# A change to a kernel

A Trainium2 kernel in raw Bass. Each change is traced through the code before it is run; then its result is given, and at the end why.

## The inputs

From the reference program:

~~~python
kernel_name = 'mk_adj_resnorm_d1_adj_r2_1f7e69'
_drawn_inputs = setup_inputs
def setup_inputs(seed: int=0):
    np.random.seed(seed)
    _w = jnp.asarray
    def _rec_inputs():
        import jax
        import jax.numpy as jnp
        _gk = jax.random.key(seed)
        x = -0.0001071 + 1.001 * jax.random.normal(jax.random.fold_in(_gk, 1), (8, 1500, 64), jnp.float32)
        _w = (1.0 + jnp.arange(1500, dtype=jnp.float32)) ** (-0.5)
        _w = _w / _w.mean()
        _pij = jnp.clip(0.0106667 * _w[:, None] * _w[None, :], 0.0, 1.0)
        _a = jax.random.uniform(jax.random.fold_in(_gk, 2), (8, 1500, 1500)) < _pij
        _af = _a.astype(jnp.float32)
        adj = _af
        return (x, adj)
    x, adj = _rec_inputs()
    def _L0_gnn_setup():
        import jax, jax.numpy as jnp
        import numpy as np
        B, N, F = (2, 1500, 64)
        H, OUT, ATT = (4, 16, 16)
        DENSITY = 0.01
        key = jax.random.key(seed)
        ks = jax.random.split(key, 6)
        h = jax.random.normal(ks[0], (B, N, F), dtype=jnp.float32)
        a = (jax.random.uniform(ks[1], (B, N, N)) < DENSITY).astype(jnp.float32)
        glorot = lambda k, shape: jax.random.uniform(k, shape, jnp.float32, -1.0, 1.0) * jnp.sqrt(6.0 / (shape[-2] + shape[-1]))
        kernel = glorot(ks[2], (H, F, OUT))
        attention_kernel = glorot(ks[3], (H, F, ATT))
        attention_kernel_2 = glorot(ks[4], (H, F, ATT))
        bias = jax.random.normal(ks[5], (1, 1, H, OUT), dtype=jnp.float32) * 0.01
        return {'h': h, 'a': a, 'kernel': kernel, 'attention_kernel': attention_kernel, 'attention_kernel_2': attention_kernel_2, 'bias': bias}
    _L0_gnn_all = _L0_gnn_setup()
    _L0_gnn_in = {k: v for k, v in _L0_gnn_all.items() if k in ('kernel', 'attention_kernel', 'attention_kernel_2', 'bias')}
    del _L0_gnn_all
    return {'x': x, 'adj': adj, 'L0_gnn_kernel': _L0_gnn_in['kernel'], 'L0_gnn_attention_kernel': _L0_gnn_in['attention_kernel'], 'L0_gnn_attention_kernel_2': _L0_gnn_in['attention_kernel_2'], 'L0_gnn_bias': _L0_gnn_in['bias']}
def setup_inputs(seed=0):
    import zlib
    import numpy as np
    out = dict(_drawn_inputs(seed))
    spreads = {}
    factors = {'L0_gnn_bias': 7.56}
    for name, (base, spread) in spreads.items():
        noise = np.random.default_rng([zlib.crc32(name.encode()), seed]).standard_normal(out[name].shape)
        drawn = base * np.exp(spread * noise) if base else spread * noise
        out[name] = jnp.asarray(drawn.astype(out[name].dtype))
    for name, factor in factors.items():
        out[name] = (out[name] * factor).astype(out[name].dtype)
    return out
~~~

## The kernel

This version passes the check below. Parts that the changes do not touch are left out, as marked.

~~~python
from contextlib import ExitStack
import concourse.bass as bass
from concourse import mybir
F32 = mybir.dt.float32
BF16 = mybir.dt.bfloat16
I32 = mybir.dt.int32
ALU = mybir.AluOpType
ACT = mybir.ActivationFunctionType
AX_X = mybir.AxisListType.X
P = 128
B, N, F, H, D = 8, 1500, 64, 4, 16
T = 125
NT = N // T
SJ = 4
# ... lines 15 to 22 stand in the diff
GAIN = 4.0
SCALE = 0.05
EPS = 1e-5
SELF_PART = (0, 0, 1, 1, 0, 2)
OTHER_PART = (0, 1, 0, 1, 2, 0)
# ... lines 28 to 34 stand in the diff
CONSTS = 13
STACK_DMAS = 2 * H * len(SELF_PART)
XT_ROUNDS = 2
# ... lines 38 to 47 stand in the diff
            return ctx.enter_context(nc.sbuf_tensor(name, shape, dt))
        def sem(name):
            return ctx.enter_context(nc.semaphore(name))
        w_proj = sb("w_proj", [F, 2 * HF], F32)
        w_val = sb("w_val", [F, HF], F32)
        bias_rep = sb("bias_rep", [P, HF], F32)
        ident = sb("ident", [P, P], F32)
        head_sum = sb("head_sum", [P, 2 * H], F32)
        x_sb = [sb(f"x_sb{p}", [P, NT, F], F32) for p in range(2)]
        xT = sb("xT", [F, N], F32)
        proj = sb("proj", [P, N], F32)
        rest = sb("rest", [P, N], F32)
        parts = [sb(f"part{k}", [P, N], BF16) for k in range(3)]
        self_st = [sb(f"self_st{p}", [KR, H, N], BF16) for p in range(2)]
        other_st = [sb(f"other_st{p}", [KR, H, NPAD], BF16) for p in range(2)]
        vals = [sb(f"vals{p}", [P, NT, H, OW], F32) for p in range(2)]
        stage = sb("stage", [P, SJ, N], F32)
        am1 = [sb(f"am1_{k}", [P, SJ, NPAD], BF16) for k in range(2)]
        shift = sb("shift", [P, H, NT, T], BF16)
        probs = sb("probs", [P, 3, H, W], F32)
        relu_dve = sb("relu_dve", [P, 2, W], F32)
# ... lines 69 to 72 left out
        yb = sb("yb", [P, SJ, HF], F32)
        sq = sb("sq", [P, SJ, HF], F32)
        mean = sb("mean", [P, SJ], F32)
        cent = [sb(f"cent{p}", [P, NT, HF], F32) for p in range(2)]
        var = sb("var", [P, NT], F32)
        rstd = sb("rstd", [P, NT], F32)
# ... lines 79 to 82 left out
        safe = [sb(f"safe{p}", [1, 1], I32) for p in range(2)]
# ... lines 84 to 88 left out
        numer = ctx.enter_context(nc.psum_tensor("numer", [P, 512], F32))
        misc = ctx.enter_context(nc.psum_tensor("misc", [P, 512], F32))
        weights_in = sem("weights_in")
        x_in = sem("x_in")
        stage_in = [sem(f"stage_in{j}") for j in range(SJ)]
        stage_free = sem("stage_free")
        consts = sem("consts")
        misc_full = sem("misc_full")
        misc_free = sem("misc_free")
        splits = sem("splits")
        stacks_in = sem("stacks_in")
        scored = sem("scored")
        half = sem("half")
        leaky_act = sem("leaky_act")
        leaky_dve = sem("leaky_dve")
        masked = sem("masked")
        expd = sem("expd")
        pv_done = sem("pv_done")
        numer_free = sem("numer_free")
        resid = sem("resid")
        squared = sem("squared")
        epi = sem("epi")
        mean_ready = sem("mean_ready")
        centered = sem("centered")
        newton = sem("newton")
        rstd_ready = sem("rstd_ready")
        normed = sem("normed")
# ... lines 116 to 119 left out
        safe_ready = sem("safe_ready")
        big_adj_in = sem("big_adj_in")
        big_scored = sem("big_scored")
        big_read = sem("big_read")
        big_max = sem("big_max")
        big_turned = sem("big_turned")
        big_parts = sem("big_parts")
        shift_in = sem("shift_in")
        shift_zeroed = sem("shift_zeroed")
# ... lines 129 to 137 stand in the diff
                sp.dma_start(x_sb[buf][0:T, :, :],
                             x[b, :, :].rearrange("(j p) f -> p j f", p=T)).then_inc(x_in, 16)
            def load_adj(b, tile, j):
# ... lines 141 to 148 stand in the diff
                                     parts[OTHER_PART[g]][HF + h * D:HF + (h + 1) * D, :]).then_inc(stacks_in, 16)
            sp.sem_inc(shift_zeroed, 16)
            sp.sem_inc(stored[0], 16)
            sp.sem_inc(stored[1], 16)
            load_x(0, 0)
            sp.dma_start(w_proj[:, 0:HF].rearrange("f (h d) -> f h d", h=H),
                         w_self.rearrange("h f d -> f h d")).then_inc(weights_in, 16)
            sp.dma_start(w_proj[:, HF:2 * HF].rearrange("f (h d) -> f h d", h=H),
                         w_other.rearrange("h f d -> f h d")).then_inc(weights_in, 16)
            sp.dma_start(w_val[:, :].rearrange("f (h d) -> f h d", h=H),
                         w_feat.rearrange("h f d -> f h d")).then_inc(weights_in, 16)
            sp.dma_start(bias_rep[:, :],
                         bias.rearrange("a b h d -> (a b) (h d)").broadcast_to([P, HF])).then_inc(weights_in, 16)
            for j in range(SJ):
                load_adj(0, j, j)
            sp.wait_ge(splits, SPLITS - 1)
            sp.wait_ge(consts, CONSTS)
# ... lines 166 to 212 stand in the diff
            pool.sem_inc(normed, 1)
            pool.memset(ident[:, :], 0.0).then_inc(consts, 1)
            pool.memset(head_sum[:, :], 1.0).then_inc(consts, 1)
            pool.memset(shift[:, :, :, :], 0.0).then_inc(consts, 1)
            for p in range(2):
                pool.memset(vals[p][:, :, :, :], 0.0).then_inc(consts, 1)
                pool.memset(other_st[p][:, :, N:NPAD], 0.0).then_inc(consts, 1)
# ... lines 220 to 223 left out
            pool.affine_select(out=head_sum[:, :], in_=head_sum[:, :], compare_op=ALU.is_ge, fill=0.0, base=0,
                               pattern=[[-D, 2 * H]], channel_multiplier=1).then_inc(consts, 1)
# ... lines 226 to 239 left out
            def convert(buf, j):
                pool.sem_inc(gate, 1)
                pool.tensor_scalar(am1[buf][0:T, j, 0:N], stage[0:T, j, :], -1.0, 1.0,
                                   ALU.add, ALU.mult).then_inc(stage_free, 1)
            def split(done):
                pool.sem_inc(gate, 1)
                pool.tensor_scalar(parts[0][:, :], proj[:, :], 1.0, 0.0, ALU.mult, ALU.add).then_inc(splits, 1)
                pool.wait_ge(splits, done + 1)
                pool.tensor_tensor(rest[:, :], proj[:, :], parts[0][:, :], ALU.subtract).then_inc(splits, 1)
                pool.wait_ge(splits, done + 2)
                pool.sem_inc(gate, 1)
                pool.tensor_scalar(parts[1][:, :], rest[:, :], 1.0, 0.0, ALU.mult, ALU.add).then_inc(splits, 1)
                pool.wait_ge(splits, done + 3)
                pool.tensor_tensor(rest[:, :], rest[:, :], parts[1][:, :], ALU.subtract).then_inc(splits, 1)
                pool.wait_ge(splits, done + 4)
                pool.sem_inc(gate, 1)
# ... lines 256 to 294 stand in the diff
            pe.wait_ge(consts, CONSTS)
            pe.wait_ge(weights_in, 64)
            def xT_round(buf, r, n):
                pe.wait_ge(misc_free, n)
                for k in range(3):
                    j = 6 * r + 2 * k
                    m = nc.tensor.transpose(misc[:, k * T:(k + 1) * T],
                                            x_sb[buf][0:T, j:j + 2, :].rearrange("p j f -> p (j f)"),
                                            ident[0:T, 0:T])
                m.then_inc(misc_full, 1)
            def proj_round(r, n):
                pe.wait_ge(misc_free, n)
# ... lines 307 to 324 left out
            def prep_round(buf, r, n, split_done):
                if r < XT_ROUNDS:
                    xT_round(buf, r, n)
                elif r < PROJ_ROUNDS:
                    proj_round(r - XT_ROUNDS, n)
                elif r < VALS_ROUNDS:
                    vals_round(r - PROJ_ROUNDS, n)
                else:
                    norms_round(r - VALS_ROUNDS, n, split_done)
            def out_round(n):
                pe.wait_ge(misc_free, n)
                for j in range(SJ):
                    m = nc.tensor.transpose(misc[0:T, j * P:(j + 1) * P], o_sb[:, j * T:(j + 1) * T], ident[:, :])
                m.then_inc(misc_full, 1)
# ... lines 339 to 454 stand in the diff
            dve.sem_inc(big_read, 1)
            dve.sem_inc(misc_free, 1)
            dve.sem_inc(numer_free, 1)
            dve.sem_inc(pv_done, 3)
            def take(buf, r, n, flags):
                dve.wait_ge(misc_full, n)
                if r < XT_ROUNDS:
# ... lines 462 to 465 left out
                    m.then_inc(misc_free, 1)
# ... lines 467 to 475 left out
                elif r == VALS_ROUNDS:
                    nc.vector.reduce_max(norm[0:T, 0:2 * H],
                                         misc[0:T, 0:NT * 2 * H].rearrange("p (c k) -> p k c", k=2 * H),
                                         axis=AX_X).then_inc(misc_free, 1)
                elif r == VALS_ROUNDS + 1:
                    nc.vector.reduce_max(norm_t[0:2 * H, 0:1], misc[0:2 * H, 0:P], axis=AX_X).then_inc(misc_free, 1)
                else:
                    nc.vector.reduce_max(flag_f[0:1, 0:1], misc[0:1, 0:H], axis=AX_X).then_inc(flag, 1)
                    nc.vector.reduce_max(flag_f[0:1, 1:2], misc[0:1, H:2 * H], axis=AX_X).then_inc(misc_free, 1)
                    dve.wait_ge(misc_free, n + 1)
                    dve.wait_ge(flag, flags + 1)
                    nc.vector.tensor_tensor(flag_f[0:1, 2:3], flag_f[0:1, 0:1], flag_f[0:1, 1:2],
                                            ALU.mult).then_inc(flag, 1)
                    dve.wait_ge(flag, flags + 2)
                    nc.vector.tensor_scalar(flag_f[0:1, 3:4], flag_f[0:1, 2:3], 1.0 / 16, SAFE * SAFE,
# ... lines 491 to 549 stand in the diff
                                            ALU.mult).then_inc(misc_free, 1)
                elif step == 4:
                    dve.wait_ge(misc_free, misc_n + 1)
                    nc.vector.tensor_tensor(ob[0:T, :, :], ob[0:T, :, :],
# ... lines 554 to 632 stand in the diff
    import concourse.bacc as _bacc
    from concourse import mybir as _mybir
    from concourse.bass_utils import run_bass_kernel_spmd as _run
    nc = _bacc.Bacc("TRN2", target_bir_lowering=False, num_devices=1)
    arrays, args = {}, []
# ... lines 638 to 641 left out
    out = nc.dram_tensor("out", (B, N, F), F32, kind="ExternalOutput").ap()
# ... lines 643 to 645 left out
~~~

## The check

Each version is built for the chip and then run in the instruction-level simulator with its race detector on. The run must end, and the outputs must be finite and agree with the reference within bounds. A version can fail by a data race, a semaphore race, a deadlock, NaN or inf, wrong values, a read of memory that it has not written, or a refusal by the build. The simulator fills memory that was never written with NaN and refuses most reads of bytes that still belong to an earlier tile.

## Change 1, to the kernel above

~~~diff
--- before.py
+++ after.py
@@ -15,8 +15,10 @@
 W = SJ * T
 NS = NT // SJ
 NPAD = 1536
-PAIRS = 2 * NT
-QB = NS * PAIRS
+UNITS = H * NT
+UB = NS * UNITS
+BANKS = 6
+LEAD = 4
 HF = H * D
 OW = 32
 BIG = 2.0 ** 100
@@ -28,7 +30,8 @@
 KR = D * len(SELF_PART)
 SAFE = 60.0
 ROOT_STEPS = 3
-NEWTON = NS + 2 + 3 * ROOT_STEPS
+ROOT = 3 + 3 * ROOT_STEPS
+NEWTON = NS + ROOT - 1
 SPLITS = 6
 MAXIMA = NT * H
 PARTS = 7
@@ -38,10 +41,15 @@
 PROJ_ROUNDS = XT_ROUNDS + NS
 VALS_ROUNDS = PROJ_ROUNDS + 2
 PREP_ROUNDS = VALS_ROUNDS + 3
-PREP_AT = [*range(4, 4 + 2 * VALS_ROUNDS, 2), 40, 43, 46]
-OUT_AT = [PAIRS * (s + 1) + 4 for s in range(NS - 1)]
-FINISH_AFTER = (2, 6, 7, 8, 9, 10, 11, 12, 18)
 ROUNDS = PREP_ROUNDS + NS
+PREP_AT = [26, 30, 34, 38, 42, 64, 68, 78, 82, 88]
+OUT_AT = 6
+FINISH_AT = (3, 9, 13, 15, 17, 19, 21, 23, 29)
+ROOT_AT = 33
+_USES = [n for _, n in sorted([(u, n) for n, u in enumerate(PREP_AT)] + [(UNITS * k + OUT_AT, -1 - k) for k in range(NS)])]
+PREP_PLACE = [1 + _USES.index(k) for k in range(PREP_ROUNDS)]
+OUT_PLACE = [1 + _USES.index(-1 - k) for k in range(NS)]
+OUT_PLACE_LAST = [1, 2, 3]
 def gat_layer(nc, x, adj, w_feat, w_self, w_other, bias, out):
     with ExitStack() as ctx:
         def sb(name, shape, dt):
@@ -129,9 +137,16 @@
         gate = sem("gate")
         stored = [sem(f"stored{p}") for p in range(2)]
         block = ctx.enter_context(nc.Block())
-        def at(i, par, per, n):
-            return i * (2 * per) + (par * per + n)
-        NEXT = lambda i, par: 2 * i + 1 if par == 0 else (2 * i + 2) % B
+        def at(b, per, n):
+            return b * per + n
+        def use(b, n):
+            return b * ROUNDS + (PREP_ROUNDS - 1 + n)
+        def batches(eng, batch):
+            batch(0, 0, first=True)
+            with eng.Fori(0, B // 2 - 1) as i:
+                batch(2 * i + 1, 1)
+                batch(2 * i + 2, 0)
+            batch(B - 1, 1, last=True)
         @block.sync
         def _(sp):
             def load_x(b, buf):
@@ -141,8 +156,8 @@
                 sp.dma_start(stage[0:T, j, :], adj[b, tile * T:(tile + 1) * T, :]).then_inc(stage_in[j], 16)
             def stack(buf):
                 for g in range(len(SELF_PART)):
+                    rows = slice(g * D, (g + 1) * D)
                     for h in range(H):
-                        rows = slice(g * D, (g + 1) * D)
                         sp.dma_start(self_st[buf][rows, h, :],
                                      parts[SELF_PART[g]][h * D:(h + 1) * D, :]).then_inc(stacks_in, 16)
                         sp.dma_start(other_st[buf][rows, h, 0:N],
@@ -166,47 +181,55 @@
             stack(0)
             def shift_rows(k):
                 return shift[T + k:T + k + 1, :, :, :].rearrange("p h j n -> p (h j) n")
-            def large_scores(i, par):
+            def large_scores(b):
                 with sp.Fori(0, NT) as t:
-                    sp.wait_ge(big_read, at(i, par, MAXIMA, 1) + t * H)
-                    sp.dma_start(rest[0:T, :], adj[2 * i + par, bass.ts(t, T), :]).then_inc(big_adj_in, 16)
-                sp.wait_ge(big_parts, at(i, par, PARTS, PARTS))
+                    sp.wait_ge(big_read, at(b, MAXIMA, 1) + t * H)
+                    sp.dma_start(rest[0:T, :], adj[b, bass.ts(t, T), :]).then_inc(big_adj_in, 16)
+                sp.wait_ge(big_parts, at(b, PARTS, PARTS))
                 for k in range(3):
                     sp.dma_start(shift_rows(k), max_part[k][:, :]).then_inc(shift_in, 16)
-            with sp.Fori(0, B // 2) as i:
-                for par in range(2):
-                    sp.wait_ge(safe_ready, at(i, par, 1, 1))
-                    sp.sem_inc(gate, 1)
-                    small = sp.value_load(safe[par][0:1, 0:1], min_val=0, max_val=1)
+            def store(b, par):
+                sp.wait_ge(normed, at(b, 1, 2))
+                sp.dma_start(out[b, :, :].rearrange("(j p) f -> p j f", p=T),
+                             cent[par][0:T, :, :]).then_inc(stored[par], 16)
+            def batch(b, par, first=False, last=False):
+                sp.wait_ge(safe_ready, at(b, 1, 1))
+                sp.sem_inc(gate, 1)
+                small = sp.value_load(safe[par][0:1, 0:1], min_val=0, max_val=1)
+                with sp.If(small == 0):
+                    large_scores(b)
+                with sp.Else():
+                    sp.sem_inc(big_adj_in, 16 * NT)
+                    sp.sem_inc(shift_in, 16 * 3)
+                for st in range(NS):
+                    if not (last and st == NS - 1):
+                        for j in range(SJ):
+                            sp.wait_ge(stage_free, at(b, NT, st * SJ + j + SJ + 1))
+                            if st == NS - 1:
+                                load_adj(b + 1, j, j)
+                            else:
+                                load_adj(b, (st + 1) * SJ + j, j)
+                    if st == 1:
+                        if not last:
+                            sp.wait_ge(resid, at(b, NS, 1))
+                            load_x(b + 1, 1 - par)
+                            sp.wait_ge(splits, at(b, SPLITS, 2 * SPLITS - 1))
+                            stack(1 - par)
+                        if not first:
+                            store(b - 1, 1 - par)
+                if last:
+                    store(b, par)
+                else:
                     with sp.If(small == 0):
-                        large_scores(i, par)
-                    with sp.Else():
-                        sp.sem_inc(big_adj_in, 16 * NT)
-                        sp.sem_inc(shift_in, 16 * 3)
-                    sp.wait_ge(resid, at(i, par, NS, 1))
-                    load_x(NEXT(i, par), 1 - par)
-                    for st in range(NS):
-                        last = st == NS - 1
-                        for j in range(SJ):
-                            sp.wait_ge(stage_free, at(i, par, NT, st * SJ + j + SJ + 1))
-                            load_adj(NEXT(i, par) if last else 2 * i + par, j if last else (st + 1) * SJ + j, j)
-                        if st == 1:
-                            sp.wait_ge(splits, at(i, par, SPLITS, 2 * SPLITS - 1))
-                            stack(1 - par)
-                    with sp.If(small == 0):
-                        sp.wait_ge(masked, at(i, par, QB, QB + 1))
+                        sp.wait_ge(masked, at(b, UB, UB + 1))
                         sp.dma_start(shift[T:P, :, :, :].rearrange("p h j n -> p (h j) n"),
                                      zero_row[0:3, :].unsqueeze(1).broadcast_to([3, MAXIMA, T])
                                      ).then_inc(shift_zeroed, 16)
                     with sp.Else():
                         sp.sem_inc(shift_zeroed, 16)
-                    sp.wait_ge(normed, at(i, par, 1, 2))
-                    sp.dma_start(out[2 * i + par, :, :].rearrange("(j p) f -> p j f", p=T),
-                                 cent[par][0:T, :, :]).then_inc(stored[par], 16)
+            batches(sp, batch)
             for p in range(2):
                 sp.wait_ge(stored[p], 16 * (B // 2) + 16)
-            sp.wait_ge(shift_zeroed, 16 * (B + 1))
-            sp.wait_ge(stacks_in, 16 * STACK_DMAS * (B + 1))
         @block.gpsimd
         def _(pool):
             pool.sem_inc(stage_free, SJ)
@@ -256,39 +279,44 @@
                 pool.tensor_scalar(parts[2][:, :], rest[:, :], 1.0, 0.0, ALU.mult, ALU.add).then_inc(splits, 1)
                 pool.wait_ge(splits, done + 5)
                 pool.tensor_tensor(rest[:, :], proj[:, :], proj[:, :], ALU.mult).then_inc(splits, 1)
-            def center(i, par, st):
-                rows = cent[par][0:T, st * SJ:(st + 1) * SJ, :]
-                pool.wait_ge(mean_ready, at(i, par, NS, st + 1))
+            def center(b, par, st):
+                buf = par if st >= 0 else 1 - par
+                rows = cent[buf][0:T, st % NS * SJ:(st % NS + 1) * SJ, :]
+                pool.wait_ge(mean_ready, at(b, NS, st + 1))
                 if st == 0:
-                    pool.wait_ge(stored[par], 16 * i + 16)
-                pool.tensor_tensor(rows, yb[0:T, :, :],
-                                   mean[0:T, :].unsqueeze(2).broadcast_to([T, SJ, HF]),
+                    pool.wait_ge(stored[par], (b - par) * 8 + 16)
+                pool.tensor_tensor(rows, yb[0:T, :, :], mean[0:T, :].unsqueeze(2).broadcast_to([T, SJ, HF]),
                                    ALU.subtract).then_inc(centered, 1)
-                pool.wait_ge(centered, at(i, par, NS, st + 1))
+                pool.wait_ge(centered, at(b, NS, st + 1))
                 pool.tensor_tensor(sq[0:T, :, :], rows, rows, ALU.mult).then_inc(squared, 1)
+            def scale_rows(b, par):
+                pool.wait_ge(rstd_ready, at(b, 1, 1))
+                pool.tensor_tensor(cent[par][0:T, :, :], cent[par][0:T, :, :],
+                                   rstd[0:T, :].unsqueeze(2).broadcast_to([T, NT, HF]), ALU.mult).then_inc(normed, 1)
             pool.wait_ge(misc_free, 1 + PROJ_ROUNDS)
             split(0)
             for j in range(SJ):
                 pool.wait_ge(stage_in[j], 16)
                 convert(0, j)
-            with pool.Fori(0, B // 2) as i:
-                for par in range(2):
-                    for st in range(NS):
-                        pool.wait_ge(masked, at(i, par, QB, st * PAIRS + 1))
+            def batch(b, par, first=False, last=False):
+                for st in range(NS):
+                    if not (last and st == NS - 1):
+                        pool.wait_ge(masked, at(b, UB, st * UNITS + 1))
                         for j in range(SJ):
-                            pool.wait_ge(stage_in[j], at(i, par, 16 * NS, 16 * (st + 2)))
+                            pool.wait_ge(stage_in[j], at(b, 16 * NS, 16 * (st + 2)))
                             convert((par * NS + st + 1) % 2, j)
-                        if st == 0:
-                            pool.wait_ge(misc_free, at(i, par, ROUNDS, PREP_ROUNDS + 1 + PROJ_ROUNDS))
-                            pool.wait_ge(stacks_in, at(i, par, 16 * STACK_DMAS, 16 * STACK_DMAS))
-                            split(at(i, par, SPLITS, SPLITS))
-                        else:
-                            center(i, par, st - 1)
-                    center(i, par, NS - 1)
-                    pool.wait_ge(rstd_ready, at(i, par, 1, 1))
-                    pool.tensor_tensor(cent[par][0:T, :, :], cent[par][0:T, :, :],
-                                       rstd[0:T, :].unsqueeze(2).broadcast_to([T, NT, HF]),
-                                       ALU.mult).then_inc(normed, 1)
+                    if not (first and st == 0):
+                        center(b, par, st - 1)
+                    if st == 0:
+                        if not last:
+                            pool.wait_ge(misc_free, use(b, PREP_PLACE[PROJ_ROUNDS - 1]) + 1)
+                            pool.wait_ge(stacks_in, at(b, 16 * STACK_DMAS, 16 * STACK_DMAS))
+                            split(at(b, SPLITS, SPLITS))
+                        if not first:
+                            scale_rows(b - 1, 1 - par)
+            batches(pool, batch)
+            center(B, 0, -1)
+            scale_rows(B - 1, 1)
         @block.tensor
         def _(pe):
             pe.sem_inc(masked, 1)
@@ -339,116 +367,109 @@
             pe.wait_ge(x_in, 16)
             for r in range(PREP_ROUNDS):
                 prep_round(0, r, r + 1, SPLITS)
-            def scores(q, par):
-                st, c, g = q // PAIRS, (q // 2) % NT, q % 2
-                for k in range(2):
-                    h = 2 * g + k
-                    m = nc.tensor.matmul(z[:, 2 * (q % 3) + k, 0:W], other_st[par][0:KR, h, c * T:c * T + P],
-                                         self_st[par][0:KR, h, st * W:(st + 1) * W], start=True, stop=False,
-                                         skip_group_check=True)
-                m.then_inc(scored, 1)
-            def masks(q, par):
-                st, c, g = q // PAIRS, (q // 2) % NT, q % 2
-                nc.tensor.matmul(z[:, 2 * (q % 3), 0:W], other_st[par][0:KR, 2 * g, c * T:c * T + P],
-                                 self_st[par][0:KR, 2 * g, st * W:(st + 1) * W], start=False, stop=True,
-                                 skip_group_check=True)
-                for k in range(2):
-                    for j in range(SJ):
-                        m = nc.tensor.matmul(z[:, 2 * (q % 3) + k, j * T:(j + 1) * T],
-                                             am1[(par * NS + st) % 2][:, j, c * T:c * T + P],
-                                             shift[:, 2 * g + k, st * SJ + j, :], start=False, stop=True,
-                                             skip_group_check=True)
+            def scores(u, b, par, again=False):
+                st, c, h = u // UNITS, (u // H) % NT, u % H
+                if not again:
+                    pe.wait_ge(expd, at(b, UB, u + 1))
+                m = nc.tensor.matmul(z[:, u % BANKS, 0:W], other_st[par][0:KR, h, c * T:c * T + P],
+                                     self_st[par][0:KR, h, st * W:(st + 1) * W], start=not again, stop=again,
+                                     skip_group_check=True)
+                if not again:
+                    m.then_inc(scored, 1)
+            def masks(u, b, par):
+                st, c, h = u // UNITS, (u // H) % NT, u % H
+                for j in range(SJ):
+                    m = nc.tensor.matmul(z[:, u % BANKS, j * T:(j + 1) * T],
+                                         am1[(par * NS + st) % 2][:, j, c * T:c * T + P],
+                                         shift[:, h, st * SJ + j, :], start=False, stop=True, skip_group_check=True)
                 m.then_inc(masked, 1)
-            def values(c, par, slot):
+            def values(t, b, par):
+                pe.wait_ge(expd, at(b, UB, H * (t + 1) + BANKS))
+                if t % NT == 0:
+                    pe.wait_ge(numer_free, at(b, NS, t // NT + 1))
                 for h in range(H):
-                    m = nc.tensor.matmul(numer[h * OW:(h + 1) * OW, 0:W], vals[par][0:T, c, h, :],
-                                         probs[0:T, slot, h, :], start=c == 0, stop=c == NT - 1,
+                    m = nc.tensor.matmul(numer[h * OW:(h + 1) * OW, 0:W], vals[par][0:T, t % NT, h, :],
+                                         probs[0:T, t % 3, h, :], start=t % NT == 0, stop=t % NT == NT - 1,
                                          skip_group_check=True)
                 m.then_inc(pv_done, 1)
-            def large_scores(i, par):
-                pe.wait_ge(expd, at(i, par, QB, 3))
+            def large_scores(b, par):
+                pe.wait_ge(expd, at(b, UB, BANKS))
                 pe.sem_inc(gate, 1)
                 with pe.Fori(0, NT) as t:
                     for h in range(H):
-                        pe.wait_ge(big_read, at(i, par, MAXIMA, h) + t * H)
+                        pe.wait_ge(big_read, at(b, MAXIMA, h) + t * H)
                         for k in range(NS):
                             m = nc.tensor.matmul(z[0:T, 3 * (h % 2) + k, 0:W],
                                                  self_st[par][0:KR, h, bass.ts(t, T)],
                                                  other_st[par][0:KR, h, k * W:(k + 1) * W], start=True, stop=True,
                                                  skip_group_check=True)
                         m.then_inc(big_scored, 1)
-                pe.wait_ge(big_parts, at(i, par, PARTS, 3))
+                pe.wait_ge(big_parts, at(b, PARTS, 3))
                 nc.tensor.transpose(z[:, 0, 0:P], row_max[:, :], ident[:, :]).then_inc(big_turned, 1)
-                pe.wait_ge(big_parts, at(i, par, PARTS, PARTS))
+                pe.wait_ge(big_parts, at(b, PARTS, PARTS))
+            def batch(b, par, first=False, last=False):
+                pe.wait_ge(stacks_in, at(b, 16 * STACK_DMAS, 16 * STACK_DMAS))
+                pe.wait_ge(safe_ready, at(b, 1, 1))
+                pe.sem_inc(gate, 1)
+                small = pe.value_load(safe[par][0:1, 0:1], min_val=0, max_val=1)
+                with pe.If(small == 0):
+                    large_scores(b, par)
+                with pe.Else():
+                    pe.sem_inc(big_scored, MAXIMA)
+                    pe.sem_inc(big_turned, 1)
+                for u in range(LEAD):
+                    scores(u, b, par)
+                for u in range(UB):
+                    if u == 0:
+                        pe.wait_ge(shift_in, at(b, 48, 48))
+                        pe.wait_ge(shift_zeroed, at(b, 16, 16))
+                    if u % UNITS == 0:
+                        pe.wait_ge(stage_free, at(b, NT, SJ + SJ * (u // UNITS + 1)))
+                    if u % 2 == 0:
+                        pe.wait_ge(leaky_act, at(b, UB // 2, u // 2 + 1))
+                        scores(u, b, par, again=True)
+                    else:
+                        pe.wait_ge(leaky_dve, at(b, UB // 2, u // 2 + 1))
+                    masks(u, b, par)
+                    if u + LEAD < UB:
+                        scores(u + LEAD, b, par)
+                    if u % H == 1:
+                        if u > H:
+                            values(u // H - 1, b, par)
+                        elif not first:
+                            values(NS * NT - 1, b - 1, 1 - par)
+                    if u in PREP_AT and not last:
+                        n = PREP_AT.index(u)
+                        if n == 0:
+                            pe.wait_ge(x_in, at(b, 16, 32))
+                        prep_round(1 - par, n, use(b, PREP_PLACE[n]), at(b, SPLITS, 2 * SPLITS))
+                    if u % UNITS == OUT_AT and not (first and u == OUT_AT):
+                        k = u // UNITS
+                        pe.wait_ge(numer_free, at(b, NS, k + 1))
+                        out_round(use(b, (OUT_PLACE_LAST if last else OUT_PLACE)[k]))
             pe.wait_ge(shift_ready, 1)
-            with pe.Fori(0, B // 2) as i:
-                for par in range(2):
-                    pe.wait_ge(stacks_in, at(i, par, 16 * STACK_DMAS, 16 * STACK_DMAS))
-                    pe.wait_ge(safe_ready, at(i, par, 1, 1))
-                    pe.sem_inc(gate, 1)
-                    small = pe.value_load(safe[par][0:1, 0:1], min_val=0, max_val=1)
-                    with pe.If(small == 0):
-                        large_scores(i, par)
-                    with pe.Else():
-                        pe.sem_inc(big_scored, MAXIMA)
-                        pe.sem_inc(big_turned, 1)
-                    prep, epilogues = 0, 0
-                    for q in range(2):
-                        pe.wait_ge(expd, at(i, par, QB, q + 1))
-                        scores(q, par)
-                    for q in range(QB):
-                        st, c, g = q // PAIRS, (q // 2) % NT, q % 2
-                        if q == 0:
-                            pe.wait_ge(shift_in, at(i, par, 48, 48))
-                            pe.wait_ge(shift_zeroed, at(i, par, 16, 16))
-                        if q % PAIRS == 0:
-                            pe.wait_ge(stage_free, at(i, par, NT, SJ + SJ * (st + 1)))
-                        pe.wait_ge(leaky_act, at(i, par, QB, q + 1))
-                        pe.wait_ge(leaky_dve, at(i, par, QB, q + 1))
-                        masks(q, par)
-                        if q + 2 < QB:
-                            pe.wait_ge(expd, at(i, par, QB, q + 3))
-                            scores(q + 2, par)
-                        if g == 1 and q > 1:
-                            t = q // 2 - 1
-                            pe.wait_ge(expd, at(i, par, QB, q + 2))
-                            if t % NT == 0:
-                                pe.wait_ge(numer_free, at(i, par, NS, t // NT + 1))
-                            values(t % NT, par, t % 3)
-                        if q in PREP_AT:
-                            if prep == 0:
-                                pe.wait_ge(x_in, at(i, par, 16, 32))
-                            prep_round(1 - par, prep, at(i, par, ROUNDS, PREP_ROUNDS + prep + epilogues + 1),
-                                       at(i, par, SPLITS, 2 * SPLITS))
-                            prep += 1
-                        if q in OUT_AT:
-                            pe.wait_ge(numer_free, at(i, par, NS, epilogues + 2))
-                            out_round(at(i, par, ROUNDS, PREP_ROUNDS + prep + epilogues + 1))
-                            epilogues += 1
-                    pe.wait_ge(expd, at(i, par, QB, QB + 3))
-                    values(NT - 1, par, (NS * NT - 1) % 3)
-                    pe.wait_ge(numer_free, at(i, par, NS, NS + 1))
-                    out_round(at(i, par, ROUNDS, PREP_ROUNDS + ROUNDS))
+            batches(pe, batch)
+            values(NS * NT - 1, B - 1, 1)
+            pe.wait_ge(numer_free, at(B, NS, 1))
+            out_round(use(B - 1, NS + 1))
         @block.scalar
         def _(act):
-            act.sem_inc(expd, 3)
-            def leaky(q):
-                bank = z[0:T, 2 * (q % 3), 0:W]
+            act.sem_inc(expd, BANKS)
+            def relu(u, b):
+                bank = z[0:T, u % BANKS, 0:W]
+                act.wait_ge(scored, at(b, UB, u + 1))
                 nc.scalar.activation(bank, bank, ACT.Relu, scale=GAIN).then_inc(leaky_act, 1)
-            with act.Fori(0, B // 2) as i:
-                for par in range(2):
-                    act.wait_ge(scored, at(i, par, QB, 1))
-                    leaky(0)
-                    for q in range(QB):
-                        if q + 1 < QB:
-                            act.wait_ge(scored, at(i, par, QB, q + 2))
-                            leaky(q + 1)
-                        act.wait_ge(masked, at(i, par, QB, q + 2))
-                        if q % 2 == 0:
-                            act.wait_ge(pv_done, at(i, par, NS * NT, q // 2 + 1))
-                        nc.scalar.activation(probs[0:T, (q // 2) % 3, 2 * (q % 2):2 * (q % 2) + 2, :],
-                                             z[0:T, 2 * (q % 3):2 * (q % 3) + 2, 0:W], ACT.Exp,
-                                             scale=SCALE).then_inc(expd, 1)
+            def batch(b, par, first=False, last=False):
+                relu(0, b)
+                for u in range(UB):
+                    if u % 2 == 0 and u + 2 < UB:
+                        relu(u + 2, b)
+                    act.wait_ge(masked, at(b, UB, u + 2))
+                    if u % H == 0:
+                        act.wait_ge(pv_done, at(b, NS * NT, u // H + 1))
+                    nc.scalar.activation(probs[0:T, (u // H) % 3, u % H, :], z[0:T, u % BANKS, 0:W], ACT.Exp,
+                                         scale=SCALE).then_inc(expd, 1)
+            batches(act, batch)
         @block.vector
         def _(dve):
             dve.sem_inc(resid, 1)
@@ -491,59 +512,59 @@
                                             ALU.mult, ALU.is_le).then_inc(flag, 1)
                     dve.wait_ge(flag, flags + 3)
                     nc.vector.tensor_copy(safe[buf][0:1, 0:1], flag_f[0:1, 3:4]).then_inc(safe_ready, 1)
-            def large_scores(i, par):
+            def large_scores(b):
                 with dve.Fori(0, NT) as t:
-                    dve.wait_ge(big_adj_in, at(i, par, 16 * NT, 16) + t * 16)
+                    dve.wait_ge(big_adj_in, at(b, 16 * NT, 16) + t * 16)
                     nc.vector.tensor_scalar(rest[0:T, :], rest[0:T, :], -1.0, BIG,
                                             ALU.add, ALU.mult).then_inc(big_max, 1)
                     for h in range(H):
-                        dve.wait_ge(big_max, at(i, par, MAXIMA + NT, h + 1) + t * (H + 1))
-                        dve.wait_ge(big_scored, at(i, par, MAXIMA, h + 1) + t * H)
+                        dve.wait_ge(big_max, at(b, MAXIMA + NT, h + 1) + t * (H + 1))
+                        dve.wait_ge(big_scored, at(b, MAXIMA, h + 1) + t * H)
                         nc.vector.tensor_tensor(proj[0:T, :].rearrange("p (k n) -> p k n", k=NS),
                                                 z[0:T, 3 * (h % 2):3 * (h % 2) + 3, 0:W],
                                                 rest[0:T, :].rearrange("p (k n) -> p k n", k=NS),
                                                 ALU.add).then_inc(big_read, 1)
-                        dve.wait_ge(big_read, at(i, par, MAXIMA, h + 2) + t * H)
+                        dve.wait_ge(big_read, at(b, MAXIMA, h + 2) + t * H)
                         nc.vector.reduce_max(row_max[0:T, bass.ds(h * NT + t, 1)], proj[0:T, :],
                                              axis=AX_X).then_inc(big_max, 1)
                 mx, tmp = row_max[0:T, 0:MAXIMA], row_tmp[0:T, 0:MAXIMA]
-                dve.wait_ge(big_max, at(i, par, MAXIMA + NT, MAXIMA + NT))
+                dve.wait_ge(big_max, at(b, MAXIMA + NT, MAXIMA + NT))
                 nc.vector.tensor_scalar(tmp, mx, -BIG / 1024, None, ALU.is_gt).then_inc(big_parts, 1)
-                dve.wait_ge(big_parts, at(i, par, PARTS, 1))
+                dve.wait_ge(big_parts, at(b, PARTS, 1))
                 nc.vector.scalar_tensor_tensor(tmp, mx, -1.0, tmp, ALU.mult, ALU.mult).then_inc(big_parts, 1)
-                dve.wait_ge(big_parts, at(i, par, PARTS, 2))
+                dve.wait_ge(big_parts, at(b, PARTS, 2))
                 nc.vector.scalar_tensor_tensor(mx, tmp, 1.0 + GAIN, tmp, ALU.mult, ALU.min).then_inc(big_parts, 1)
-                dve.wait_ge(big_turned, at(i, par, 1, 1))
+                dve.wait_ge(big_turned, at(b, 1, 1))
                 turned, left = z[0:MAXIMA, 0, 0:T], row_tmp[0:MAXIMA, 0:T]
                 nc.vector.tensor_copy(max_part[0][:, :], turned).then_inc(big_parts, 1)
-                dve.wait_ge(big_parts, at(i, par, PARTS, 4))
+                dve.wait_ge(big_parts, at(b, PARTS, 4))
                 nc.vector.tensor_tensor(left, turned, max_part[0][:, :], ALU.subtract).then_inc(big_parts, 1)
-                dve.wait_ge(big_parts, at(i, par, PARTS, 5))
+                dve.wait_ge(big_parts, at(b, PARTS, 5))
                 nc.vector.tensor_copy(max_part[1][:, :], left).then_inc(big_parts, 1)
-                dve.wait_ge(big_parts, at(i, par, PARTS, 6))
+                dve.wait_ge(big_parts, at(b, PARTS, 6))
                 nc.vector.tensor_tensor(max_part[2][:, :], left, max_part[1][:, :],
                                         ALU.subtract).then_inc(big_parts, 1)
-            def leaky(q, i, par):
-                bank = z[0:T, 2 * (q % 3) + 1, 0:W]
-                dve.wait_ge(scored, at(i, par, QB, q + 1))
-                nc.vector.tensor_scalar(relu_dve[0:T, q % 2, :], bank, 0.0, GAIN,
+            def leaky(u, b):
+                bank, v = z[0:T, u % BANKS, 0:W], u // 2
+                dve.wait_ge(scored, at(b, UB, u + 1))
+                nc.vector.tensor_scalar(relu_dve[0:T, v % 2, :], bank, 0.0, GAIN,
                                         ALU.max, ALU.mult).then_inc(half, 1)
-                dve.wait_ge(half, at(i, par, QB, q + 1))
-                nc.vector.tensor_tensor(bank, bank, relu_dve[0:T, q % 2, :],
-                                        ALU.add).then_inc(leaky_dve, 1)
-            def finish(step, st, i, par, misc_n):
+                dve.wait_ge(half, at(b, UB // 2, v + 1))
+                nc.vector.tensor_tensor(bank, bank, relu_dve[0:T, v % 2, :], ALU.add).then_inc(leaky_dve, 1)
+            def finish(step, st, b, par, misc_n):
+                buf, t0 = par if st >= 0 else 1 - par, st % NS * SJ
                 summed = misc[0:T, 0:SJ * P].rearrange("p (j c) -> p j c", c=OW)
                 if step == 0:
-                    dve.wait_ge(pv_done, at(i, par, NS * NT, (st + 1) * NT + 3))
+                    dve.wait_ge(pv_done, at(b, NS * NT, (st + 1) * NT + 3))
                     nc.vector.tensor_copy(o_sb[:, :], numer[:, 0:W]).then_inc(numer_free, 1)
                 elif step == 1:
                     dve.wait_ge(misc_full, misc_n)
                     nc.vector.tensor_scalar(den[0:T, :], summed[:, :, D], 1e-30, None, ALU.max).then_inc(epi, 1)
                 elif step == 2:
-                    dve.wait_ge(epi, at(i, par, 4 * NS, 4 * st + 1))
+                    dve.wait_ge(epi, at(b, 4 * NS, 4 * st + 1))
                     nc.vector.reciprocal(rden[0:T, :], den[0:T, :]).then_inc(epi, 1)
                 elif step == 3:
-                    dve.wait_ge(epi, at(i, par, 4 * NS, 4 * st + 2))
+                    dve.wait_ge(epi, at(b, 4 * NS, 4 * st + 2))
                     nc.vector.tensor_tensor(ob[0:T, :, :].rearrange("p j (h d) -> p (j h) d", d=D),
                                             summed[:, :, 0:D],
                                             rden[0:T, :].unsqueeze(2).broadcast_to([T, SJ * H, D]),
@@ -554,79 +575,70 @@
                                             bias_rep[0:T, :].unsqueeze(1).broadcast_to([T, SJ, HF]),
                                             ALU.add).then_inc(epi, 1)
                 elif step == 5:
-                    dve.wait_ge(epi, at(i, par, 4 * NS, 4 * st + 3))
+                    dve.wait_ge(epi, at(b, 4 * NS, 4 * st + 3))
                     nc.vector.scalar_tensor_tensor(yb[0:T, :, :], ob[0:T, :, :], 0.0,
-                                                   x_sb[par][0:T, st * SJ:(st + 1) * SJ, :], ALU.max,
+                                                   x_sb[buf][0:T, t0:t0 + SJ, :], ALU.max,
                                                    ALU.add).then_inc(resid, 1)
                 elif step == 6:
-                    dve.wait_ge(resid, at(i, par, NS, st + 2))
+                    dve.wait_ge(resid, at(b, NS, st + 2))
                     nc.vector.reduce_sum(mean[0:T, :], yb[0:T, :, :], axis=AX_X).then_inc(epi, 1)
                 elif step == 7:
-                    dve.wait_ge(epi, at(i, par, 4 * NS, 4 * st + 4))
+                    dve.wait_ge(epi, at(b, 4 * NS, 4 * st + 4))
                     nc.vector.tensor_scalar(mean[0:T, :], mean[0:T, :], 1.0 / HF, None,
                                             ALU.mult).then_inc(mean_ready, 1)
                 elif step == 8:
-                    dve.wait_ge(squared, at(i, par, NS, st + 1))
-                    nc.vector.reduce_sum(var[0:T, st * SJ:(st + 1) * SJ], sq[0:T, :, :],
+                    dve.wait_ge(squared, at(b, NS, st + 1))
+                    nc.vector.reduce_sum(var[0:T, t0:t0 + SJ], sq[0:T, :, :],
                                          axis=AX_X).then_inc(newton, 1)
-            def inverse_root(i, par):
-                n = [NS]
-                def before():
-                    dve.wait_ge(newton, at(i, par, NEWTON, n[0]))
-                    n[0] += 1
+            def inverse_root(step, b):
                 v, y, t = var[0:T, :], rstd[0:T, :], nwt[0:T, :]
-                before()
-                nc.vector.tensor_scalar(v, v, 1.0 / HF, EPS, ALU.mult, ALU.add).then_inc(newton, 1)
-                before()
-                dve.wait_ge(normed, at(i, par, 1, 1))
-                nc.vector.tensor_scalar(t.bitcast(I32), v.bitcast(I32), 1, None,
-                                        ALU.logical_shift_right).then_inc(newton, 1)
-                before()
-                nc.vector.tensor_scalar(y.bitcast(I32), t.bitcast(I32), -1.0, float(0x5F3759DF),
-                                        ALU.mult, ALU.add).then_inc(newton, 1)
-                for step in range(ROOT_STEPS):
-                    before()
+                dve.wait_ge(newton, at(b, NEWTON, NS + step))
+                if step == 0:
+                    nc.vector.tensor_scalar(v, v, 1.0 / HF, EPS, ALU.mult, ALU.add).then_inc(newton, 1)
+                elif step == 1:
+                    nc.vector.tensor_scalar(t.bitcast(I32), v.bitcast(I32), 1, None,
+                                            ALU.logical_shift_right).then_inc(newton, 1)
+                elif step == 2:
+                    dve.wait_ge(normed, at(b, 1, 1))
+                    nc.vector.tensor_scalar(y.bitcast(I32), t.bitcast(I32), -1.0, float(0x5F3759DF),
+                                            ALU.mult, ALU.add).then_inc(newton, 1)
+                elif step % 3 == 0:
                     nc.vector.tensor_tensor(t, y, y, ALU.mult).then_inc(newton, 1)
-                    before()
+                elif step % 3 == 1:
                     nc.vector.scalar_tensor_tensor(t, t, -0.5, v, ALU.mult, ALU.mult).then_inc(newton, 1)
-                    before()
+                else:
                     nc.vector.scalar_tensor_tensor(y, t, 1.5, y, ALU.add, ALU.mult
-                                                   ).then_inc(*((rstd_ready, 1) if step == ROOT_STEPS - 1
-                                                                else (newton, 1)))
-                assert n[0] == NEWTON + 1
+                                                   ).then_inc(rstd_ready if step == ROOT - 1 else newton, 1)
             dve.wait_ge(consts, CONSTS)
             dve.wait_ge(pads, 4)
             for r in range(PREP_ROUNDS):
                 take(0, r, r + 1, 0)
-            with dve.Fori(0, B // 2) as i:
-                for par in range(2):
-                    dve.wait_ge(safe_ready, at(i, par, 1, 1))
-                    dve.sem_inc(gate, 1)
-                    small = dve.value_load(safe[par][0:1, 0:1], min_val=0, max_val=1)
-                    with dve.If(small == 0):
-                        large_scores(i, par)
-                    with dve.Else():
-                        dve.sem_inc(big_read, MAXIMA)
-                        dve.sem_inc(big_max, MAXIMA + NT)
-                        dve.sem_inc(big_parts, PARTS)
-                    prep, epilogues = 0, 0
-                    for q in range(QB):
-                        leaky(q, i, par)
-                        if q - 1 in PREP_AT:
-                            take(1 - par, prep, at(i, par, ROUNDS, PREP_ROUNDS + prep + epilogues + 1),
-                                 at(i, par, 3, 3))
-                            prep += 1
-                        if q - 2 in OUT_AT:
-                            epilogues += 1
-                            late = prep + epilogues
-                        for step, dq in enumerate(FINISH_AFTER):
-                            st = (q - dq) // PAIRS - 1
-                            if q >= PAIRS + 1 and (q - dq) % PAIRS == 0 and 0 <= st < NS - 1:
-                                finish(step, st, i, par,
-                                       at(i, par, ROUNDS, PREP_ROUNDS + late) if step else None)
-                    for step in range(9):
-                        finish(step, NS - 1, i, par, at(i, par, ROUNDS, PREP_ROUNDS + ROUNDS))
-                    inverse_root(i, par)
+            def batch(b, par, first=False, last=False):
+                dve.wait_ge(safe_ready, at(b, 1, 1))
+                dve.sem_inc(gate, 1)
+                small = dve.value_load(safe[par][0:1, 0:1], min_val=0, max_val=1)
+                with dve.If(small == 0):
+                    large_scores(b)
+                with dve.Else():
+                    dve.sem_inc(big_read, MAXIMA)
+                    dve.sem_inc(big_max, MAXIMA + NT)
+                    dve.sem_inc(big_parts, PARTS)
+                for u in range(1, UB, 2):
+                    leaky(u, b)
+                    if u - 3 in PREP_AT and not last:
+                        n = PREP_AT.index(u - 3)
+                        take(1 - par, n, use(b, PREP_PLACE[n]), at(b, 3, 3))
+                    k = u // UNITS
+                    if u % UNITS in FINISH_AT and not (first and k == 0):
+                        finish(FINISH_AT.index(u % UNITS), k - 1, b, par,
+                               use(b, (OUT_PLACE_LAST if last else OUT_PLACE)[k]))
+                    if u - ROOT_AT in range(0, 2 * ROOT, 2) and not first:
+                        inverse_root((u - ROOT_AT) // 2, b - 1)
+            batches(dve, batch)
+            for step in range(len(FINISH_AT)):
+                finish(step, -1, B, 0, use(B - 1, NS + 1))
+            for step in range(ROOT):
+                inverse_root(step, B - 1)
 _INS = ["x", "adj", "L0_gnn_kernel", "L0_gnn_attention_kernel", "L0_gnn_attention_kernel_2", "L0_gnn_bias"]
 def kernel(**inputs):
     import numpy as _np
~~~

### Trace

1. The hunks, in order.
 - Constants: UNITS=48, UB=144, BANKS=6, LEAD=4, ROOT=12, NEWTON=14; PREP_AT, OUT_AT, FINISH_AT, ROOT_AT and place tables for `misc`.
 - Helpers: `at(b, per, n)`, `use(b, n)`, and `batches` with batch 0 and batch 7 peeled around a 3-trip Fori.
 - SP: reordered `load_x`, `stack`, `store`; two end waits removed.
 - Pool: `center` takes st=-1; `scale_rows(b-1)` runs in batch b.
 - PE: one unit per bank of `z`; a second score matmul on even units; last `values` and `out_round` deferred to the next batch.
 - ACT: relu on even units, exp per unit.
 - DVE: leaky on odd units; `finish` and `inverse_root` spread over the next batch.

2. Banks of `z`. `scores(u)` waits `expd` >= 144b+u+1, with `expd` starting at 6. For u=6 in batch 0 it needs 7, so exp(0) is done. For u=0 in batch 1 it needs 145, so 139 exps, through exp(138). 138%6=0 and 144%6=0, so this is the same bank. The last, u=143, needs exp(137), and 137%6=5=143%6. Bank reuse is ordered.

3. Is the in-place leaky sum right? Even u: PE writes s with start=True, ACT waits `scored` u+1 and writes 4·relu(s), PE waits `leaky_act` 72b+u//2+1 and adds s again. The Trainium skill's PSUM page says ACT writes leave has_written alone and a matmul without first_mm adds where the bit is set; the first score matmul set columns 0:500. Odd u: DVE forms max·4, waits `half` 72b+v+1, adds. Each `half` and `leaky_dve` gets 72 increments a batch. `relu_dve[v%2]` reuse: `scores(u)` follows masks(u-4), which waited for v-2's add. At a batch boundary the new scores follow masks(143). Both halves hold.

4. Exp and `probs`. ACT waits `masked` 144b+u+2 (initial 1), so masks(u) is done. For u%4==0 it waits `pv_done` 36b+t+1, initial 3: values(t-3). Batch 1, t=2 needs 39, that is 36 values, including values(35) issued at u=1 of batch 1, before any PE wait on exp(8). Slots are t%3 and 36%3=0. `values(t)` waits `expd` 4(t+1)+6, exactly 4t+4 exps.

5. Can ACT and PE wait on each other? ACT order: relu(0), relu(2), exp(0), exp(1), relu(4), exp(2). relu(4) needs scores(4), issued after masks(0), which needs relu(0) only. exp(1) needs masks(1), reached after scores(4), whose bank is free. In the middle, relu(u+2) needs scores issued after masks(u-2), waiting exp(u-4), already earlier on ACT. At the end relu(144) is skipped. No cycle.

6. `numer`. Initial `numer_free` is 1. Strips finish at u%48==3: batch 0 at 51 and 99 give 3. Batch 1, u=5 needs 3·1+1=4, supplied by DVE at u=3 after `pv_done` 39. Values(35,0) is at PE u=1. Finally PE waits 25 = 1+24. `out_round` at u%48==6 waits the same number, so `o_sb` is complete. `vals[1-par]` is rewritten only from u=67 through a later PE `misc_full`.

7. `misc` numbering. Sorted uses: 6, 26, 30, 34, 38, 42, 54, 64, 68, 78, 82, 88, 102, places 1 to 13. use(b,n)=13b+9+n. Initial rounds take 1..10; batch 0 skips place 1 and takes 11..22; batch 1 takes 23..35; batch 6 ends at 100; batch 7 uses 101, 102, 103; the tail 104. No number is missing or doubled.

8. Does DVE drain `misc` before PE needs it? Takes occur at PREP_AT+3: 29, 33, 37, 41, 45, 67, 71, 81, 85, 91. PE at 30 waits the take at 29; scores(29) were issued at PE u=25. PE at 64 waits step 3 at 63; scores(63) were issued at 59. PE at 82 waits 81, issued at 77. The DVE order matches the use order, since steps 1 to 3 run at 9..15, 57..63, 105..111. This closes.

9. Adjacency. `stage_free` starts at 4, strip 0 makes 8. PE u=0 needs 8, u=48 needs 12, u=96 needs 16, then 20 in batch 1. Pool converts strip 1 at `masked` 1, strip 2 at 49, next strip 0 at 97; am1 index b·3+st alternates. SP reloads stage[j] at j+5, j+9, j+13, always after that j was converted. Batch 7 omits only the next batch's loads and convert.

10. Cycle through SP, Pool and DVE? SP in st=1 issues strip 2, then waits `resid` 3b+1 (DVE u=19), then `splits` 6b+11, then `normed` b+1 for the store. PE needs x at u=26, after DVE 19 can run. Pool's split waits the take at DVE 45. `scale_rows(b-1)` waits `rstd_ready` from DVE u=55; PE u=48 needs only the earlier strip 1. Strip 2 conversion follows and PE needs it at 96. Norm rounds at 78 need split, which needs nothing past DVE 45. No cycle.

11. Deferred epilogue. At st=-1: epi waits 12b-3, 12b-2, 12b-1, 12b; batch 1 gives 9..12 after two strips' 8, consistent with step 1 adding the ninth. `resid` waits 3b+1, `mean_ready` 3b, `centered` 3b, `squared` 3b. buf is 1-par and rows are 8:12. `load_x` waits the same resid, so x is read first. `yb` and `mean` are protected by step 8's squared wait before the next strip.

12. Root. Three step-8 increments plus eleven give 14. Steps wait 14(b-1)+3..14 at u=33..55; step 8 at 29 precedes. Step 11 increments `rstd_ready`. The `normed` wait moved to step 2, the first write of `rstd`; `nwt` has no Pool reader. The next `var` write is at u=77.

13. `cent`. center(b, st=0) waits stored[par] 8(b-par)+16: b=2 needs 32, one store; b=7 needs 64, three stores (1, 3, 5). The initial 16 is included. The end needs 80, four stores each. store(b-1) waits `normed` b+1, one for the initial and b rows.

14. Removed end waits: batch 7 issues no stack and no shift_zeroed work. Earlier increments were waited on by PE at the start of batch 7, `stacks_in` 768·8 and `shift_zeroed` 128.

15. Large path: PE waits `expd` 144b+6, all earlier exps; the trailing PV work touches `probs` and `numer`, not `z`. `rest` and `proj` were last used before `safe_ready`. With these input scales a quarter of the product of the largest head norms likely lies below the bound of 60, so this path is not expected to run.

16. Forecast. No fault follows. The riskiest access is the deferred last strip reading `x_sb[1-par]` while SP reloads that buffer; `sp.wait_ge(resid, at(b, NS, 1))` closes it. Remaining risk is in the builder's handling of the peeled loop expressions.

Verdict before the run: it passes the check (chance of passing: 91 in 100).

### Result

The version passed the check.

## Why change 1 passed

A near version deadlocked:

~~~text
DeadlockException: Deadlock detected!
simulate(): machine quiescent with 54 timeline(s) still parked — deadlock:
  core 0 I-10813: parked on SemWait { wait: SyncWait { sync_type: semaphore, id: 108, ant_name: Some("misc_full"), wait_mode: sem_ge_imm, wait_value: Some(17), wait_reg: None }, receive_overhead_ns: 7 }
  core 0 I-1873: parked on SemWait { wait: SyncWait { sync_type: semaphore, id: 109, ant_name: Some("misc_free"), wait_mode: sem_ge_imm, wait_value: Some(17), wait_reg: None }, receive_overhead_ns: 29 }
[cut]
~~~

From that version to this one:

~~~diff
--- before.py
+++ after.py
@@ -43,5 +43,5 @@
 PREP_ROUNDS = VALS_ROUNDS + 3
 ROUNDS = PREP_ROUNDS + NS
-PREP_AT = [26, 30, 34, 38, 42, 58, 62, 78, 82, 88]
+PREP_AT = [26, 30, 34, 38, 42, 64, 68, 78, 82, 88]
 OUT_AT = 6
 FINISH_AT = (3, 9, 13, 15, 17, 19, 21, 23, 29)
~~~

The tightest place is the shared `misc` bank on batches that have a next batch. The middle output round is issued at PE u=54 and is use 16 in batch 0. DVE releases it only in `finish` step 3, at u=63 (`FINISH_AT[3]` is 15, plus 48). `PREP_AT` puts the next preparation round at u=64, and DVE takes it at u=67. When PE stops on `misc_free` at u=64, it has already issued everything DVE needs to reach 63: `scores(63)` was issued at u=59.

The near version differs only in `58, 62` against `64, 68`. There the next round is use 17, issued at u=58, and PE must first see `misc_free` 17. One initial increment plus 16 released uses make 17, so step 3 must have run. DVE, however, calls `take` for that round at u=61, two units before step 3, and waits for `misc_full` 17. Each engine waits for the other. The message prints exactly these two waits, both with value 17.

The deciding rule comes from the code: one bank, one use at a time, numbered alike on both engines, so DVE's program order must follow the use order. The message confirms it.

On a chip. No chip run of this version is shown, and a pass in the simulator leaves that open.

The trace in hindsight. The forecast was right. Step 8 decided it, with step 7's numbering: takes at 67 and 71 follow step 3 at 63, and `scores(63)` goes out at 59. Recounted, `misc` uses 1 to 104, the semaphore totals and the bank reuse agree with the code. Step 15 rests on a guess that "this path is not expected to run"; which branch ran is not printed, so the pass does not settle the large-score path. Step 16 named the `x_sb` reload as the riskiest access; its `resid` wait does close it, but the near run shows that the `misc` schedule was the tighter place. The pass also settles the doubt about the peeled loop expressions in the build.

To carry over. When rounds sharing one buffer are re-spaced on a producer and a consumer queue, list the consumer's statements in program order and check that each release comes before its wait for the next numbered use.
